# A change to a kernel

A Trainium2 kernel in raw Bass. Each change is traced through the code before it is run; then its result is given, and at the end why.

## The inputs

From the reference program:

~~~python
kernel_name = 'mk_seq_postln_d1_jaxref_r4_0fdc2e'
_drawn_inputs = setup_inputs
def setup_inputs(seed: int=0):
    np.random.seed(seed)
    _w = jnp.asarray
    def _L0_attn_setup():
        import jax, jax.numpy as jnp
        import numpy as np
        LN_EPS = 1e-05
        def _phi(x):
            return jax.nn.elu(x) + 1.0
        key = jax.random.key(seed)
        ks = jax.random.split(key, 5)
        B, N, D = (4, 2048, 256)
        s = 1.0 / np.sqrt(D)
        return {'H': jax.random.normal(ks[0], (B, N, D), dtype=jnp.float32), 'W_qkv': jax.random.normal(ks[1], (3 * D, D), dtype=jnp.float32) * s, 'b_qkv': jax.random.normal(ks[2], (3 * D,), dtype=jnp.float32) * 0.01, 'W_proj': jax.random.normal(ks[3], (D, D), dtype=jnp.float32) * s, 'b_proj': jax.random.normal(ks[4], (D,), dtype=jnp.float32) * 0.01, 'gamma': jnp.ones((D,), dtype=jnp.float32), 'beta': jnp.zeros((D,), dtype=jnp.float32)}
    _L0_attn_in = _L0_attn_setup()
    def _L0_ffn_setup():
        import jax, jax.numpy as jnp
        import numpy as np
        B, S, H = (4, 512, 256)
        E = 8
        GS = 2
        NG = E // GS
        F = int(H * 4 * (2.0 / 3.0))
        key = jax.random.key(seed)
        ks = jax.random.split(key, 7)
        sc_h = 1.0 / np.sqrt(H)
        sc_f = 1.0 / np.sqrt(F)
        return {'x': jax.random.normal(ks[0], (B, S, H), dtype=jnp.float32), 'Wr': jax.random.normal(ks[1], (H, E), dtype=jnp.float32) * sc_h, 'br': jnp.zeros((E,), dtype=jnp.float32), 'W_up': jax.random.normal(ks[2], (NG, H, F), dtype=jnp.float32) * sc_h, 'b_up': jax.random.normal(ks[3], (NG, F), dtype=jnp.float32) * 0.01, 'W_down': jax.random.normal(ks[4], (E, F, H), dtype=jnp.float32) * sc_f, 'b_down': jax.random.normal(ks[5], (E, H), dtype=jnp.float32) * 0.01}
    _L0_ffn_in = _L0_ffn_setup()
    _d = {'L0_attn_H': _L0_attn_in['H'], 'L0_attn_W_qkv': _L0_attn_in['W_qkv'], 'L0_attn_b_qkv': _L0_attn_in['b_qkv'], 'L0_attn_W_proj': _L0_attn_in['W_proj'], 'L0_attn_b_proj': _L0_attn_in['b_proj'], 'L0_attn_gamma': _L0_attn_in['gamma'], 'L0_attn_beta': _L0_attn_in['beta'], 'L0_ffn_Wr': _L0_ffn_in['Wr'], 'L0_ffn_br': _L0_ffn_in['br'], 'L0_ffn_W_up': _L0_ffn_in['W_up'], 'L0_ffn_b_up': _L0_ffn_in['b_up'], 'L0_ffn_W_down': _L0_ffn_in['W_down'], 'L0_ffn_b_down': _L0_ffn_in['b_down']}
    _x0 = _d['L0_attn_H']
    _d['L0_attn_H'] = jax.random.normal(jax.random.fold_in(jax.random.key(seed), 1), (1, 4096, 256), dtype=_x0.dtype)
    del _x0
    return _d
def setup_inputs(seed=0):
    import zlib
    import numpy as np
    out = dict(_drawn_inputs(seed))
    spreads = {'L0_attn_gamma': (1.0, 0.2), 'L0_attn_beta': (0.0, 0.1), 'L0_ffn_br': (0.0, 0.1)}
    factors = {'L0_ffn_b_up': 25.214, 'L0_ffn_b_down': 8.0}
    for name, (base, spread) in spreads.items():
        noise = np.random.default_rng([zlib.crc32(name.encode()), seed]).standard_normal(out[name].shape)
        drawn = base * np.exp(spread * noise) if base else spread * noise
        out[name] = jnp.asarray(drawn.astype(out[name].dtype))
    for name, factor in factors.items():
        out[name] = (out[name] * factor).astype(out[name].dtype)
    return out
~~~

## The kernel

This version passes the check below. Parts that the changes do not touch are left out, as marked.

~~~python
from contextlib import ExitStack
import numpy as np
import concourse.bass as bass
from concourse import mybir
P = 128
ALU = mybir.AluOpType
ACT = mybir.ActivationFunctionType
AX = mybir.AxisListType
F32 = mybir.dt.float32
BF16 = mybir.dt.bfloat16
I32 = mybir.dt.int32
N = 4096
D = 256
C = D // P
HEADS = 16
HD = D // HEADS
HH = HEADS // C
TB = 4
BLK = TB * P
NT = N // P
NB = NT // TB
E = 8
GS = 2
G = E // GS
F = int(D * 4 * (2.0 / 3.0))
FT = -(-F // P)
FR = F - (FT - 1) * P
KSEL = N // E
KT = KSEL // P
# ... lines 30 to 37 stand in the diff
LATE = E - GS
# ... lines 39 to 44 stand in the diff
C_TILE = C_FOUR + KT
C_PART = C_TILE + NT
C_HALF = C_PART + 1
# ... lines 48 to 53 left out
R_ALL = R_BR + E
PER = N // 2 // P
PARTS = 3
HALF = PER // TB
def constants():
    p = np.arange(P)
# ... lines 60 to 67 stand in the diff
    c[:, C_TILE:C_TILE + NT] = np.arange(NT)
    c[:, C_PART] = p
    c[:, C_HALF:C_HALF + 2 * TB] = -0.5
# ... lines 71 to 78 stand in the diff
            return ctx.enter_context(nc.sbuf_tensor(name, shape, dt))
        def sem(name):
            return ctx.enter_context(nc.semaphore(name))
        table = nc.dram_tensor("table", [N, ROW], F32, kind="Internal").ap()
# ... lines 83 to 89 stand in the diff
        wr_s = sb("wr_s", [P, C, E])
        bq_s = sb("bq_s", [P, C])
        bv_s = sb("bv_s", [1, D])
        bup_s = sb("bup_s", [P, G, FT])
        h_all = sb("h_all", [P, NT, HC])
        ht_all = sb("ht_all", [P, C, N])
        heads = sb("heads", [P, NT, D])
        early = heads[:].rearrange("p t d -> p (t d)")
        ht_ring = early[:, 0:2 * C * BLK].rearrange("p (a c n) -> p a c n", a=2, c=C)
        kx, kneg, kexp = (early[:, at * D:(at + 4) * D].rearrange("p (a d) -> p a d", a=2) for at in (8, 12, 16))
        key = early[:, 20 * D:28 * D].rearrange("p (a u d) -> p a u d", a=4, u=2)
# ... lines 101 to 104 left out
        qrel = sb("qrel", [P, C, BLK])
        qexp = sb("qexp", [P, C, BLK])
# ... lines 107 to 120 left out
        bp_left = sb("bp_left", [P, D])
        bp_parts = sb("bp_parts", [PARTS * 32, D], BF16)
        pick_parts = sb("pick_parts", [PARTS * 32, P], BF16)
# ... lines 124 to 158 stand in the diff
        idp = sb("idp", [P, 2 * KT])
        idx = sb("idx", [P, E, KT], I32)
        gate = sb("gate", [P, E, KT])
        wup_s = sb("wup_s", [P, C, F])
        wdn_s = sb("wdn_s", [P, FT, D])
        xg = sb("xg", [P, 2, KT, ROW])
        xgt = sb("xgt", [P, C, KSEL])
        yb = sb("yb", [P, KT, D])
        y_late = early[:, 0:KT * D].rearrange("p (j d) -> p j d", j=KT)
# ... lines 168 to 174 stand in the diff
        s_stood = sem("s_stood")
        s_keyw = sem("s_keyw")
        s_rows = sem("s_rows")
        s_wts = sem("s_wts")
# ... lines 179 to 219 left out
        s_lg = sem("s_lg")
        s_soft = sem("s_soft")
        s_exp = sem("s_exp")
# ... lines 223 to 233 stand in the diff
        s_pickmm = sem("s_pickmm")
        s_slot = sem("s_slot")
        s_spare = sem("s_spare")
        s_iotas = sem("s_iotas")
# ... lines 238 to 240 left out
        s_hot = sem("s_hot")
# ... lines 242 to 269 left out
        ident = cs[:, C_ID:C_ID + P]
        table_t = table.rearrange("(s p) c -> p s c", p=P)
# ... lines 272 to 313 left out
        def _(sp):
# ... lines 315 to 355 left out
            def store(m, u):
                stand(sp, s_x1, TB * m + (u + 1 + TB))
                tile = TB * m + u
                sp.dma_start(table_t[:, bass.ds(tile, 1), 0:D], x1[:, u:u + 1, :]).then_inc(s_x1out[u], 16)
                sp.dma_start(ysum_t[:, bass.ds(tile, 1), :], x1[:, u:u + 1, :]).then_inc(s_x1out[u], 16)
            def regroup(row, t):
                sp.dma_start(att[:, t % TB:t % TB + 1, :], heads[:, bass.ds(row, 1), :]).then_inc(s_attin[t % TB], 16)
            def move(n, t, kind):
# ... lines 364 to 366 left out
                if has_row(kind, t, 0) and not (kind in ("begin", "again") if t == 0 else kind in ("attended", "last")):
                    if t == 1 and kind in ("begin", "again"):
                        sp.wait_ge(s_att, (PER if kind == "begin" else NT) + 2)
                    stand(sp, s_turnmm, row)
                    regroup(row + 3, t + 3)
# ... lines 372 to 380 stand in the diff
                    load_up(e // GS)
                sp.wait_ge(s_dmm, KT * e)
                load_down(e)
# ... lines 384 to 386 left out
            for b in range(NB):
                tiles = slice(b * TB, (b + 1) * TB)
                sp.dma_start(h_all[:, tiles, 0:D], ysum_t[:, tiles, :]).then_inc(s_yin[b], 16)
            def store_block(b):
                tiles = slice(b * TB, (b + 1) * TB)
# ... lines 392 to 395 left out
            sp.wait_ge(s_dmm, KT * (E - 1))
# ... lines 397 to 408 left out
        def _(pe):
            def keys(i, j, kind):
                bank = j % 2
                if has(kind, j, 0):
# ... lines 413 to 415 left out
                    for u in range(2):
                        for c in range(C):
                            at = (2 * (j % 2) + u) * P
                            mm = pe.matmul(ps[:, bank, u * D:(u + 1) * D], ht_ring[:, j // 2, c, at:at + P],
                                           wqkv_s[:, c, D:2 * D], start=(c == 0), stop=(c == C - 1))
                    mm.then_inc(s_kmm, 1)
                if has(kind, j, 2):
# ... lines 423 to 429 left out
                    for u in range(2):
                        for c in range(C):
                            begins = kind == "first" and back == 0 and u == 0
                            ends_ = kind == "drain" and j == 1 and u == 1
                            mm = pe.matmul(ps[:, 2 + c, 0:HC], key[:, back % 4, u, c * P:(c + 1) * P],
# ... lines 435 to 437 left out
            def queries(n, m):
                for c in range(C):
                    mm = pe.matmul(ps[:, m, :], wqkv_s[:, c, m * P:(m + 1) * P], ht_all[:, c, bass.ds(n * BLK, BLK)],
# ... lines 441 to 454 left out
            for c in range(C):
                mm = pe.transpose(ps[0:1, 5, c * P:(c + 1) * P], kh[:, c, D:D + 1], ident)
            mm.then_inc(s_khtmm, 1)
            pe.wait_ge(s_kht, 2)
            for c in range(C):
                half = slice(c * P, (c + 1) * P)
# ... lines 461 to 463 left out
                mm = pe.matmul(ps[:, 6, half], k1row[:, half], bv_s[:, half], start=False, stop=True)
            mm.then_inc(s_kvmm, 1)
            def turn_tiles(n, t, kind):
# ... lines 467 to 470 left out
                if has_row(kind, t, 0):
# ... lines 472 to 477 left out
                    for c in range(C):
                        mm = pe.transpose(ps[:, 4, c * P:(c + 1) * P], source[:, c * P:(c + 1) * P], ident)
                    turns = 1
                if has_row(kind, t, 5):
                    pe.wait_ge(s_x1, row - 4 + TB)
                    for c in range(C):
                        mm = pe.transpose(ps[:, 4, D + c * P:D + (c + 1) * P], x1[:, (t - 5) % TB, c * P:(c + 1) * P], ident)
# ... lines 485 to 487 left out
            def tokens(n, t, kind):
                row = TB * (n - HALF) + t
                if attends(kind):
# ... lines 491 to 493 left out
                    for c in range(C):
                        mm = pe.matmul(ps[:, 2 + t % 2, c * (P + HH):(c + 1) * (P + HH)], qt[:, c, t * P:(t + 1) * P],
# ... lines 496 to 499 left out
                if has_row(kind, t, 6):
                    pe.wait_ge(s_turned, row + 1)
                    for c in range(C):
                        mm = pe.matmul(ps[:, 7, bass.ds((row - 6) * E, E)], turned[:, (t - 1) % TB, C + c, :], wr_s[:, c, :],
                                       start=(c == 0), stop=(c == C - 1))
                    mm.then_inc(s_lmm, 1)
                if has_row(kind, t, 1):
                    pe.wait_ge(s_turned, row + 1)
                    pe.wait_ge(s_zg, row)
                    bank = ps[:, 5 + (t - 1) % 2, 0:D]
                    pe.matmul(bank, pick_parts[:], bp_parts[:], start=True, stop=False)
                    for c in range(C):
                        mm = pe.matmul(bank, turned[:, (t - 1) % TB, c, :], wp_s[:, c, :], start=False, stop=(c == C - 1))
                    mm.then_inc(s_zmm, 1)
# ... lines 514 to 518 left out
                if kind == "begin" and t == 0:
                    turn_tiles(n, t, kind)
# ... lines 521 to 541 stand in the diff
                    mm = pe.matmul(ps[:, 6, 0:2 * KT], hot[:, :, s], pay[:, s].rearrange("p w k -> p (w k)"),
                                   start=(s == 0), stop=(s == NT - 1))
                mm.then_inc(s_idmm, 1)
            def turn(e):
                if e:
                    pe.wait_ge(s_gat[e % 2], 16 * KT * (e // 2 + e % 2))
                for k in range(KT):
                    if e == 0:
                        pe.wait_ge(s_first[k], 16)
                    for c in range(C):
                        mm = pe.transpose(ps[:, 2 + c, k * P:(k + 1) * P], xg[:, e % 2, k, c * P:(c + 1) * P], ident)
                mm.then_inc(s_xtmm, 1)
            def expert(e):
                last = e == E - 1
# ... lines 556 to 558 left out
                for f in range(FT):
                    width = P if f < FT - 1 else FR
                    pe.wait_ge(s_mid, e * FT + (f + 1))
                    for c in range(C):
# ... lines 563 to 569 stand in the diff
                pe.wait_ge(s_wdn, 32 * e + 32)
                for j in range(KT):
                    if last:
                        bank = (4, 5, 2, 3)[j]
                    else:
                        bank = 4 + j % 2
                    if not last or j < 2:
                        pe.wait_ge(s_y, e * KT + (j + 1))
                    for f in range(FT):
                        rows_ = P if f < FT - 1 else FR + 1
                        if j == 0:
                            pe.wait_ge(s_mid, e * FT + (f + 3))
# ... lines 582 to 590 stand in the diff
        @block.vector
        def _(dve):
            dve.memset(h_all[:, :, D:HC], 1.0).then_inc(s_ones, 1)
            dve.sem_inc(s_kx, 2)
            def keys(i, j, kind):
                if has(kind, j, 0):
# ... lines 597 to 599 left out
                    dve.tensor_tensor(kx[:, j % 2, :].rearrange("p (u d) -> p u d", u=2),
                                      ps[:, j % 2, :].rearrange("p (u d) -> p u d", u=2),
                                      rw[:, R_BK:R_BK + D].unsqueeze(1).to_broadcast([P, 2, D]), ALU.add).then_inc(s_kx, 1)
# ... lines 603 to 617 left out
            done = 1
            for part in range(1, PARTS):
                at = slice(32 * part, 32 * part + 32)
# ... lines 621 to 629 left out
            def make_q(n, half):
# ... lines 631 to 633 left out
                dve.scalar_tensor_tensor(out=qt[:, :, cols], in0=qexp[:, :, cols], scalar=1.0, in1=qrel[:, :, cols],
                                         op0=ALU.min, op1=ALU.add).then_inc(s_q, 1)
# ... lines 636 to 639 left out
            dve.wait_ge(s_wts, 16 * 9)
            for c in range(C):
                dve.tensor_scalar(kvk[:, c, P:P + HH], cs[:, C_HEAD8:C_HEAD8 + HH], kh[:, c, D:D + 1], None, ALU.mult)
# ... lines 643 to 648 left out
            dve.tensor_tensor(kvk[:, :, 0:P], ps[:, 6, 0:D].rearrange("p (c v) -> p c v", c=C),
                              cs[:, C_HEAD:C_HEAD + P].unsqueeze(1).to_broadcast([P, C, P]), ALU.mult).then_inc(s_kv, 1)
# ... lines 651 to 657 stand in the diff
                    u = (t - 3) % TB
                    dve.wait_ge(s_rs, tile - 2)
# ... lines 660 to 664 left out
                    dve.scalar_tensor_tensor(out=us[:, u, :], in0=zg[:, u, :], scalar=rstd[:, (t - 2) % TB, 0:1],
                                             in1=h_all[:, bass.ds(tile - 3, 1), 0:D].rearrange("p a d -> p (a d)"),
                                             op0=ALU.mult, op1=ALU.add).then_inc(s_us, 1)
                    dve.wait_ge(s_us, tile - 2)
                    dve.bn_stats(st[:, 1, :], us[:, u, :]).then_inc(s_st2, 1)
                if attends(kind):
                    dve.wait_ge(s_amm, TB * n + (t + 1))
                    bank = ps[:, 2 + t % 2, 0:C * (P + HH)].rearrange("p (c w) -> p c w", c=C)
                    dve.tensor_scalar(den[:, t].rearrange("p (c h) -> p c h", c=C), bank[:, :, P:P + HH], 1e-6, None,
# ... lines 674 to 687 left out
                if attends(kind):
# ... lines 689 to 691 left out
                    dve.tensor_tensor(heads[:, PER * w:PER * (w + 1), :].rearrange("p (c h) (j d) -> p c h j d", c=C, j=PER)[:, :, :, j, :].rearrange("p c h j d -> p c h (j d)"),
                                      bank[:, :, 0:P].rearrange("p c (h d) -> p c h d", h=HH),
                                      rden[:, t, :].rearrange("p (c h) -> p c h", c=C).unsqueeze(3).to_broadcast([P, C, HH, HD]),
                                      ALU.mult).then_inc(s_att, 1)
                if prefetches(kind) and t >= TB // 2:
                    make_q(n + 1, t - TB // 2)
                if has_row(kind, t, 1):
                    dve.wait_ge(s_mv, tile)
                    dve.scalar_tensor_tensor(out=zg[:, u, :], in0=z_bank, scalar=mv[:, t, 0, 0:1], in1=rw[:, R_GAMMA:R_GAMMA + D],
                                             op0=ALU.subtract, op1=ALU.mult).then_inc(s_zg, 1)
# ... lines 702 to 704 left out
            wide = [P, NT, E]
            dve.wait_ge(s_lmm, NT)
            dve.tensor_tensor(lg[:], ps[:, 7, 0:NT * E].rearrange("p (s e) -> p s e", e=E),
                              rw[:, R_BR:R_BR + E].unsqueeze(1).to_broadcast([P, NT, E]), ALU.add).then_inc(s_lg, 1)
# ... lines 709 to 788 stand in the diff
                dve.wait_ge(s_idp, e + 1)
                dve.scalar_tensor_tensor(out=idx[:, e, :], in0=idp[:, 0:KT], scalar=float(P), in1=idp[:, KT:2 * KT],
                                         op0=ALU.mult, op1=ALU.add).then_inc(s_idx, 1)
            def gates(e):
                if e == 0:
                    for j in range(KT):
                        dve.wait_ge(s_first[j], 16)
                else:
# ... lines 797 to 815 stand in the diff
                if first:
                    dve.wait_ge(s_fmv, first)
                for t in range(count):
                    dve.bn_stats(fst[:, t, :], row(t)).then_inc(s_fst, 1)
                for t in range(count):
# ... lines 821 to 825 left out
            def late_sum(e, j, out_):
                bank = (4, 5, 2, 3)[j] if e == E - 1 else 4 + j % 2
                dve.wait_ge(s_dmm, KT * e + (j + 1))
                dve.scalar_tensor_tensor(out=out_[:, j, :], in0=ps[:, bank, 0:D], scalar=gate[:, e, j:j + 1],
                                         in1=y_late[:, j, :], op0=ALU.mult, op1=ALU.add).then_inc(s_y, 1)
# ... lines 831 to 852 left out
        def _(act):
# ... lines 854 to 867 left out
            def tokens(n, t, kind):
                tile = TB * (n - HALF) + t
                first = 0 if has_row(kind, t, 0) else C
                last = 2 * C if has_row(kind, t, 5) else C
                if first < last:
                    act.wait_ge(s_turnmm, tile + 1)
                    act.copy(turned[:, t, first:last, :].rearrange("p c k -> p (c k)"), ps[:, 4, first * P:last * P]).then_inc(s_turned, 1)
                if has_row(kind, t, 4):
                    act.wait_ge(s_shift2, tile - 3)
                    act.wait_ge(s_x1out[t], 32 * (n - HALF))
                    act.activation(x1[:, t, :], us[:, t, :], ACT.Identity, bias=shift2[:, (t - 1) % TB:(t - 1) % TB + 1],
# ... lines 879 to 884 left out
            act.wait_ge(s_wts, 16 * 9)
            for m in range(C):
# ... lines 887 to 895 stand in the diff
                    act.copy(xgt[:, c, :], ps[:, 2 + c, :]).then_inc(s_xt, 1)
            def up(e, f):
                width = P if f < FT - 1 else FR
                act.wait_ge(s_umm, FT * e + (f + 1))
                act.activation(mid[0:width, f, :], ps[0:width, f % 2, :], ACT.Silu,
                               bias=bup_s[0:width, e // GS, f:f + 1]).then_inc(s_mid, 1)
            def expert(e):
                for f in range(FT):
                    up(e, f)
                turn(e + 1)
            act.sem_inc(s_mid, 2)
            turn(0)
            for e in range(LATE):
                expert(e)
            def normed(tile, out_, in_):
# ... lines 911 to 928 left out
        def _(pool):
            def tokens(n, t, kind):
                tile = TB * (n - HALF) + t
                first = 0 if has_row(kind, t, 1) else 1
                last = 2 if has_row(kind, t, 3) else 1
                if first < last:
                    if last == 2:
# ... lines 936 to 938 left out
                    pool.tensor_tensor(ve[:, t, first:last], mv[:, t, first:last, 1], cs[:, C_EPS:C_EPS + last - first],
                                       ALU.add).then_inc(s_ve, 1)
                    if last == 2:
                        pool.tensor_tensor(nm[:, t:t + 1], mv[:, t, 1, 0:1], cs[:, C_NEG:C_NEG + 1], ALU.mult).then_inc(s_nm, 1)
                    pool.wait_ge(s_ve, tile)
                    pool.tensor_tensor(rstd[:, t, first:last], ve[:, t, first:last], cs[:, C_HALF:C_HALF + last - first],
                                       ALU.pow).then_inc(s_rs, 1)
                if last == 2:
# ... lines 947 to 952 stand in the diff
                pool.wait_ge(s_khmm, pair + 1)
                pool.tensor_tensor(tiles, tiles, tiles, ALU.add).then_inc(s_x2late, 1)
                pool.wait_ge(s_x2late, 2 * (pair - NT // 2 + 4) + 1)
                pool.tensor_tensor(tiles, tiles, rw[:, R_BETA:R_BETA + D].unsqueeze(1).to_broadcast([P, 2, D]),
                                   ALU.add).then_inc(s_x2late, 1)
            pool.wait_ge(s_wts, 16 * 9)
# ... lines 959 to 965 stand in the diff
                    pool.wait_ge(s_gate, e - 1)
                pool.wait_ge(s_idx, e + 1)
                for j in range(KT):
                    pool.indirect_dma_start(out=xg[:, e % 2, j, :], out_offset=None, in_=table[:, :],
                                            in_offset=bass.IndirectOffsetOnAxis(ap=idx[:, e, j:j + 1], axis=0)).then_inc(s_gat[e % 2] if e else s_first[j], 16)
            def add_rows(e):
                pool.wait_ge(s_y, KT * e + (KT + 2))
                for j in range(KT):
                    pool.indirect_dma_start(out=ysum[:, :], out_offset=bass.IndirectOffsetOnAxis(ap=idx[:, e, j:j + 1], axis=0),
                                            in_=yb[:, j, :], in_offset=None, compute_op=ALU.add).then_inc(s_add, 16)
# ... lines 976 to 983 left out
            def factors(first, count):
                at = slice(first, first + count)
# ... lines 986 to 1023 left out
def kernel(L0_attn_H, L0_attn_W_qkv, L0_attn_b_qkv, L0_attn_W_proj, L0_attn_b_proj, L0_attn_gamma, L0_attn_beta,
# ... lines 1025 to 1032 left out
    cst, steps = constants()
# ... lines 1034 to 1056 left out
        args.append(nc.dram_tensor(name, a.shape, mybir.dt.from_np(a.dtype), kind="ExternalInput").ap())
# ... lines 1058 to 1061 left out
~~~

## The check

Each version is built for the chip and then run in the instruction-level simulator with its race detector on. The run must end, and the outputs must be finite and agree with the reference within bounds. A version can fail by a data race, a semaphore race, a deadlock, NaN or inf, wrong values, a read of memory that it has not written, or a refusal by the build. The simulator fills memory that was never written with NaN and refuses most reads of bytes that still belong to an earlier tile.

## Change 1, to the kernel above

~~~diff
--- before.py
+++ after.py
@@ -30,8 +30,8 @@
 EPS = 1e-5
 ROW = D + E
 HC = D + 2
+EH = E // 2
 CH = 2 * P
-NCH = N // CH
 BITS = 30
 RB = 2
 ROUNDS = BITS // RB
@@ -39,6 +39,14 @@
 NORMS = NT + GS * KT
 CAND = (1 << RB) - 1
 HIGH = (BITS - 16) // RB
+LANES = CAND + 2
+ABOVE = float(1 << 17)
+RB2 = 3
+ROUNDS2 = BITS // RB2
+CAND2 = (1 << RB2) - 1
+S_SIGN, S_LIMIT, S_ROUND = 0, LANES, LANES + CAND
+S_STEP2 = S_ROUND + 2 * LANES * (ROUNDS + 2)
+S_ALL = S_STEP2 + ROUNDS2 * CAND2
 C_ID, C_HEAD, C_SAME, C_BEFORE, C_IOTA = (P * i for i in range(5))
 C_HEAD8 = 5 * P
 C_FOUR = C_HEAD8 + HH
@@ -60,8 +68,10 @@
     c = np.zeros((P, C_ALL), np.float32)
     c[:, C_ID:C_ID + P] = np.eye(P)
     c[:, C_HEAD:C_HEAD + P] = p[:, None] // HD == p // HD
-    c[:, C_SAME:C_SAME + P] = p[:, None] % E == p % E
-    c[:, C_BEFORE:C_BEFORE + P] = (p[:, None] % E == p % E) & (p[:, None] < p)
+    tile = p // EH
+    order = tile % PER * 2 + tile // PER
+    c[:, C_SAME:C_SAME + P] = p[:, None] % EH == p % EH
+    c[:, C_BEFORE:C_BEFORE + P] = (p[:, None] % EH == p % EH) & (order[:, None] < order)
     c[:, C_IOTA:C_IOTA + P] = p
     c[:, C_HEAD8:C_HEAD8 + HH] = p[:, None] // HD == np.arange(HH)
     c[:, C_FOUR:C_FOUR + KT] = np.arange(KT)
@@ -71,8 +81,17 @@
     c[:, C_EPS:C_EPS + 2 * TB] = EPS
     c[:, C_NEG:C_NEG + 2 * TB] = -1.0
     c[:, C_PICK:C_PICK + P] = ((p % 32 == 0) & (p // 32 < PARTS))[:, None]
-    steps = [j << (BITS - RB * (r + 1)) for r in range(ROUNDS) for j in range(1, CAND + 1)]
-    return c, np.tile(np.array(steps, np.int32), (P, 1))
+    sign = [1.0] * (CAND + 1) + [-1.0]
+    steps = sign + [KSEL - 0.5] * (CAND - 1) + [2.0 * KSEL - N - 1.0]
+    for base, bits in ((0, BITS - 16), (1, 16)):
+        for r in range(bits // RB + 1):
+            step = 1 << (bits - RB * (r + 1)) if r < bits // RB else 0
+            start = base if r == 0 else 0
+            steps += [step * g for g in sign]
+            steps += [start + step * q for q in range(CAND + 1)] + [0.5 - start - step * CAND]
+    second = [j << (BITS - RB2 * (r + 1)) for r in range(ROUNDS2) for j in range(1, CAND2 + 1)]
+    line = np.concatenate([np.array(steps, np.float32), np.array(second, np.int32).view(np.float32)])
+    return c, np.tile(line, (P, 1))
 def build(nc, x, xt, xtq, wqkv, bq, bv, wp, rows, wr, wup, bup, wdn, cst, steps, out):
     with ExitStack() as ctx:
         def sb(name, shape, dt=F32):
@@ -83,7 +102,7 @@
         ysum = nc.dram_tensor("ysum", [N, D], F32, kind="Internal").ap()
         ps = ctx.enter_context(nc.psum_tensor("ps", [P, 8, 512], F32))
         cs = sb("cs", [P, C_ALL])
-        stp = sb("stp", [P, ROUNDS * CAND], I32)
+        stp = sb("stp", [P, S_ALL])
         rw = sb("rw", [P, R_ALL])
         wqkv_s = sb("wqkv_s", [P, C, 3 * D])
         wp_s = sb("wp_s", [P, C, D])
@@ -124,35 +143,44 @@
         lg = sb("lg", [P, NT, E])
         mx = sb("mx", [P, NT])
         sm = sb("sm", [P, NT])
-        prob = sb("prob", [P, NT, E])
-        sv = sb("sv", [P, CH])
-        cand = sb("cand", [P, CAND], I32)
-        thr = sb("thr", [P, 1 + CAND])
+        shifted = sb("shifted", [P, NT, E])
+        prob = sb("prob", [P, 2, NT, EH])
+        search = qrel[:].rearrange("p c n -> p (c n)").rearrange("p (a n) -> p a n", n=P)
+        high_i, low_i = (search[:, a, :].bitcast(I32) for a in range(2))
+        high, low, over, low_key, signs = (search[:, a, :] for a in range(2, 7))
+        junk = qexp[:].rearrange("p c n -> p (c n)").rearrange("p (a n) -> p a n", n=P)
+        cand = sb("cand", [P, LANES])
+        ahead = sb("ahead", [P, LANES])
+        kept = sb("kept", [P, CAND])
+        level = sb("level", [P, 1])
         cnt = sb("cnt", [P, CAND], BF16)
+        sv2 = sb("sv2", [P, P])
+        cand2 = sb("cand2", [P, CAND2], I32)
+        thr2 = sb("thr2", [P, 1 + CAND2])
+        cnt2 = sb("cnt2", [P, CAND2], BF16)
+        junk2 = sb("junk2", [P, CAND2, P], BF16)
         totals = sb("totals", [P, 2], BF16)
         same = sb("same", [P, P], BF16)
         before = sb("before", [P, P], BF16)
-        sv_high = sb("sv_high", [P, CH], BF16)
-        junk = sb("junk", [P, CAND, CH])
-        junk_high = junk[:].rearrange("p a n -> p (a n)")[:, 0:CAND * CH // 2].bitcast(BF16).rearrange("p (a n) -> p a n", n=CH)
-        chosen = sb("chosen", [P, CH])
-        place = sb("place", [P, CH])
-        above = sb("above", [P, CH])
-        equal = sb("equal", [P, CH])
-        nabove = sb("nabove", [P, CH])
-        nequal = sb("nequal", [P, CH])
+        chosen = sb("chosen", [P, P])
+        place = sb("place", [P, P])
+        above = sb("above", [P, P])
+        equal = sb("equal", [P, P])
+        nabove = sb("nabove", [P, P])
+        nequal = sb("nequal", [P, P])
         capped = junk[:, 0, :]
         taken = junk[:, 1, :]
         ends = sb("ends", [P, 4])
         need = sb("need", [P, 1])
-        slot_i = sb("slot_i", [P, CH], I32)
-        part_i = sb("part_i", [P, CH], I32)
+        slot_i = sb("slot_i", [P, P], I32)
+        part_i = sb("part_i", [P, P], I32)
         part_f = sb("part_f", [P, E, NT], BF16)
-        four_i = sb("four_i", [P, CH], I32)
-        four_f = sb("four_f", [P, CH])
+        four_i = sb("four_i", [P, P], I32)
+        four_f = sb("four_f", [P, E, NT])
         dead = ht_all[:].rearrange("p c n -> p (c n)")
         mid = dead[:, 0:FT * KSEL].rearrange("p (f k) -> p f k", f=FT)
         hot = dead[:, FT * KSEL:FT * KSEL + NT * P // 2].bitcast(BF16).rearrange("p (k s) -> p k s", s=NT)
+        iotas = sb("iotas", [P, P, NT], BF16)
         spare = sb("spare", [P, 1])
         eq4 = sb("eq4", [P, NT, KT])
         pay = sb("pay", [P, NT, 2, KT], BF16)
@@ -168,7 +196,6 @@
         y_last = early[:, 6 * KT * D:7 * KT * D].rearrange("p (j d) -> p j d", j=KT)
         o_late = early[:, KT * D:3 * KT * D].rearrange("p (k j d) -> p k j d", k=GS, j=KT)
         stats = early[:, 3 * KT * D:4 * KT * D]
-        iotas = early[:, 4 * KT * D:4 * KT * D + P * NT // 2].bitcast(BF16).rearrange("p (k s) -> p k s", s=NT)
         fst = stats[:, 0:TB * 6].rearrange("p (t s) -> p t s", t=TB)
         fmv = stats[:, 32:32 + 2 * NORMS].rearrange("p (t s) -> p t s", s=2)
         fve, frs, fmr, fnm = (stats[:, at:at + NORMS] for at in range(32 + 2 * NORMS, 32 + 6 * NORMS, NORMS))
@@ -223,11 +250,20 @@
         s_prob = sem("s_prob")
         s_probout = sem("s_probout")
         s_svmm = sem("s_svmm")
-        s_thr = sem("s_thr")
-        s_kept = sem("s_kept")
+        s_high = sem("s_high")
+        s_low = sem("s_low")
+        s_key_low = sem("s_key_low")
         s_cand = sem("s_cand")
-        s_high = sem("s_high")
+        s_ahead = sem("s_ahead")
+        s_level = sem("s_level")
         s_cnt = sem("s_cnt")
+        s_sign = sem("s_sign")
+        s_sv2 = sem("s_sv2")
+        s_thr2 = sem("s_thr2")
+        s_cand2 = sem("s_cand2")
+        s_cnt2 = sem("s_cnt2")
+        s_tot2 = sem("s_tot2")
+        s_kept2 = sem("s_kept2")
         s_tot = sem("s_tot")
         s_sel = sem("s_sel")
         s_pick = sem("s_pick")
@@ -372,9 +408,10 @@
             for t in range(TB):
                 sp.sem_inc(s_x1out[t], 32)
             tile_steps(sp, move)
-            sp.wait_ge(s_prob, 1)
-            with nc.allow_non_contiguous_dma(reason="eight probabilities a token"):
-                sp.dma_start(table_t[:, :, D:ROW], prob[:]).then_inc(s_probout, 16)
+            for h in range(2):
+                sp.wait_ge(s_prob, h + 1)
+                with nc.allow_non_contiguous_dma(reason="four probabilities a token"):
+                    sp.dma_start(table_t[:, :, D + EH * h:D + EH * (h + 1)], prob[:, h]).then_inc(s_probout, 16)
             for e in range(1, E - 1):
                 if e % GS == 0:
                     sp.wait_ge(s_umm, FT * e)
@@ -521,21 +558,26 @@
             pe.wait_ge(s_kv, 1)
             pe.wait_ge(s_parts, 8)
             tile_steps(pe, tokens)
-            pe.wait_ge(s_prob, 1)
             for h in range(2):
-                mm = pe.transpose(ps[:, 0, h * P:(h + 1) * P], prob[:, h * NCH:(h + 1) * NCH, :].rearrange("p i e -> p (i e)"), ident)
-            mm.then_inc(s_svmm, 1)
-            with pe.Fori(0, ROUNDS // 5) as turn:
-                for k in range(5):
-                    pe.wait_ge(s_cnt, 5 * turn + (k + 1))
-                    pe.matmul(ps[:, 1, 0:CAND], same[:], cnt[:], start=True, stop=True).then_inc(s_tot, 1)
-            pe.wait_ge(s_sel, 1)
-            pe.matmul(ps[:, 1, 0:1], same[:], totals[:, 0:1], start=True, stop=True)
-            pe.matmul(ps[:, 1, 1:3], before[:], totals[:], start=True, stop=True).then_inc(s_tot, 1)
-            pe.wait_ge(s_pick, 11)
-            for h in range(2):
-                mm = pe.transpose(ps[:, 0, h * P:(h + 1) * P], place[:, h * P:(h + 1) * P], ident)
-            mm.then_inc(s_pickmm, 1)
+                pe.wait_ge(s_prob, h + 1)
+                pe.transpose(ps[:, 0, h * P:(h + 1) * P], prob[:, h].rearrange("p s e -> p (s e)"), ident).then_inc(s_svmm, 1)
+            for r in range(ROUNDS):
+                pe.wait_ge(s_cnt, r + 1)
+                pe.wait_ge(s_sign, r + 1)
+                pe.matmul(ps[:, 1, 0:CAND], same[:], cnt[:], start=True, stop=True).then_inc(s_tot, 1)
+            def totals_of(h):
+                pe.wait_ge(s_sel, h + 1)
+                bank = 7 if h else 1
+                pe.matmul(ps[:, bank, 0:1], same[:], totals[:, 0:1], start=True, stop=True)
+                pe.matmul(ps[:, bank, 1:3], before[:], totals[:], start=True, stop=True).then_inc(s_tot, 1)
+            def places_of(h):
+                pe.wait_ge(s_pick, 11 * h + 11)
+                pe.transpose(ps[:, 7 if h else 0, CH:CH + P], place[:], ident).then_inc(s_pickmm, 1)
+            def count_second(r):
+                pe.wait_ge(s_cnt2, r + 1)
+                pe.matmul(ps[:, 7, 0:CAND2], same[:], cnt2[:], start=True, stop=True).then_inc(s_tot2, 1)
+            totals_of(0)
+            places_of(0)
             def lists(e):
                 pe.wait_ge(s_hot, e + 1)
                 for s in range(NT):
@@ -563,7 +605,13 @@
                         mm = pe.matmul(ps[0:width, f % 2, :], wup_s[:, c, f * P:f * P + width], xgt[:, c, :],
                                        start=(c == 0), stop=(c == C - 1))
                     mm.then_inc(s_umm, 1)
-                if e + 2 < E:
+                    if e < 2 and f in (3, FT - 1):
+                        count_second(2 + 4 * e + f // 4)
+                    if e == 2 and f == 1:
+                        totals_of(1)
+                    if e == 2 and f == 3:
+                        places_of(1)
+                if e + 2 < E and e != 2:
                     lists(e + 2)
                 if not last:
                     turn(e + 1)
@@ -582,9 +630,15 @@
                         mm = pe.matmul(ps[:, bank, 0:D], mid[0:rows_, f, j * P:(j + 1) * P], wdn_s[0:rows_, f, :],
                                        start=(f == 0), stop=(f == FT - 1))
                     mm.then_inc(s_dmm, 1)
+                    if e < 2 and j % 2:
+                        count_second(4 + 4 * e + j // 2)
+                    if e == 2 and j == 0:
+                        lists(4)
             lists(0)
+            for r in range(2):
+                count_second(r)
+            turn(0)
             lists(1)
-            turn(0)
             pe.wait_ge(s_midone, 1)
             for e in range(E):
                 expert(e)
@@ -651,7 +705,7 @@
             dve.tensor_copy(pick_parts[:], cs[0:PARTS * 32, C_PICK:C_PICK + P]).then_inc(s_parts, 1)
             dve.tensor_copy(same[:], cs[:, C_SAME:C_SAME + P])
             dve.tensor_copy(before[:], cs[:, C_BEFORE:C_BEFORE + P])
-            dve.memset(thr[:], 0.0).then_inc(s_thr, 1)
+            dve.memset(thr2[:], 0.0).then_inc(s_thr2, 1)
             def tokens(n, t, kind):
                 tile = TB * (n - HALF) + t
                 if has_row(kind, t, 3):
@@ -709,80 +763,123 @@
             dve.wait_ge(s_lg, 1)
             dve.tensor_reduce(mx[:], lg[:], AX.X, ALU.max).then_inc(s_soft, 1)
             dve.wait_ge(s_soft, 1)
-            dve.tensor_tensor(prob[:], lg[:], mx[:].unsqueeze(2).to_broadcast(wide), ALU.subtract).then_inc(s_soft, 1)
+            dve.tensor_tensor(shifted[:], lg[:], mx[:].unsqueeze(2).to_broadcast(wide), ALU.subtract).then_inc(s_soft, 1)
             dve.memset(mid[0:64, FT - 1, :], 1.0).then_inc(s_midone, 1)
             dve.wait_ge(s_exp, 1)
             dve.tensor_reduce(sm[:], lg[:], AX.X, ALU.add).then_inc(s_soft, 1)
             dve.wait_ge(s_soft, 3)
             dve.reciprocal(mx[:], sm[:]).then_inc(s_soft, 1)
             dve.wait_ge(s_soft, 4)
-            dve.tensor_tensor(prob[:], lg[:], mx[:].unsqueeze(2).to_broadcast(wide), ALU.mult).then_inc(s_prob, 1)
+            for h in range(2):
+                dve.tensor_tensor(prob[:, h], lg[:, :, EH * h:EH * (h + 1)], mx[:].unsqueeze(2).to_broadcast([P, NT, EH]),
+                                  ALU.mult).then_inc(s_prob, 1)
             dve.wait_ge(s_svmm, 1)
-            dve.tensor_copy(sv[:], ps[:, 0, 0:CH]).then_inc(s_high, 1)
+            bits = ps[:, 0, 0:P].bitcast(I32)
+            dve.tensor_scalar(high_i, bits, 16, None, ALU.arith_shift_right).then_inc(s_high, 1)
             dve.wait_ge(s_high, 1)
-            dve.tensor_copy(sv_high[:], sv[:].bitcast(BF16).rearrange("p (n h) -> p n h", h=2)[:, :, 1]).then_inc(s_cand, 1)
-            def search(r, values, out_):
-                dve.wait_ge(s_thr, r + 1)
-                dve.tensor_tensor(cand[:], thr[:, 0:1].bitcast(I32).to_broadcast([P, CAND]), stp[:, bass.ds(r * CAND, CAND)],
-                                  ALU.bitwise_or).then_inc(s_cand, 1)
-                dve.wait_ge(s_cand, r + 2)
-                for q in range(CAND):
-                    last = dve.tensor_scalar(out_[:, q, :], values, cand[:, q:q + 1].bitcast(F32), 0.0, ALU.is_ge, ALU.add,
+            dve.tensor_copy(high, high_i).then_inc(s_high, 1)
+            dve.wait_ge(s_high, 2)
+            def count(r, values, at):
+                for q in range(CAND - 1):
+                    last = dve.tensor_scalar(junk[:, q, :], values, at[:, 1 + q:2 + q], 0.0, ALU.is_ge, ALU.add,
                                              accum_out=cnt[:, q:q + 1])
                 last.then_inc(s_cnt, 1)
+            def step_on(r, line, at):
+                now = S_ROUND + 2 * LANES * line
+                dve.scalar_tensor_tensor(out=ahead[:], in0=stp[:, S_SIGN:S_SIGN + LANES], scalar=at[:, 0:1],
+                                         in1=stp[:, now + 3 * LANES:now + 4 * LANES], op0=ALU.mult, op1=ALU.add).then_inc(s_ahead, 1)
                 dve.wait_ge(s_tot, r + 1)
-                dve.scalar_tensor_tensor(out=thr[:, 1:1 + CAND], in0=ps[:, 1, 0:CAND], scalar=KSEL - 0.5,
-                                         in1=cand[:].bitcast(F32), op0=ALU.is_ge, op1=ALU.mult).then_inc(s_kept, 1)
-                dve.wait_ge(s_kept, r + 1)
-                dve.tensor_reduce(thr[:, 0:1], thr[:], AX.X, ALU.max).then_inc(s_thr, 1)
+                dve.scalar_tensor_tensor(out=kept[:], in0=ps[:, 1, 0:CAND], scalar=1.0, in1=stp[:, S_LIMIT:S_LIMIT + CAND],
+                                         op0=ALU.mult, op1=ALU.is_ge, accum_out=level[:]).then_inc(s_level, 1)
+                dve.wait_ge(s_ahead, r + 1)
+                dve.wait_ge(s_level, r + 1)
+                dve.scalar_tensor_tensor(out=cand[:], in0=stp[:, now:now + LANES], scalar=level[:, 0:1], in1=ahead[:],
+                                         op0=ALU.mult, op1=ALU.add).then_inc(s_cand, 1)
+                dve.wait_ge(s_cand, r + 1)
+            def start_of(line):
+                now = S_ROUND + 2 * LANES * line + LANES
+                return stp[:, now:now + LANES]
             for r in range(HIGH):
-                search(r, sv_high[:], junk_high)
-            with dve.Fori(0, (ROUNDS - HIGH) // 4) as turn:
-                for k in range(4):
-                    search(4 * turn + (k + HIGH), sv[:], junk)
-            dve.wait_ge(s_thr, ROUNDS + 1)
-            dve.tensor_scalar(above[:], sv[:], thr[:, 0:1], 0.0, ALU.is_gt, ALU.add, accum_out=totals[:, 0:1]).then_inc(s_pick, 1)
-            dve.tensor_scalar(equal[:], sv[:], thr[:, 0:1], 0.0, ALU.is_equal, ALU.add, accum_out=totals[:, 1:2]).then_inc(s_sel, 1)
-            dve.wait_ge(s_pick, 1)
-            dve.tensor_tensor_scan(nabove[:], above[:], above[:], 0.0, ALU.add, ALU.max).then_inc(s_pick, 1)
-            dve.wait_ge(s_sel, 1)
-            dve.tensor_tensor_scan(nequal[:], equal[:], equal[:], 0.0, ALU.add, ALU.max).then_inc(s_pick, 1)
-            dve.wait_ge(s_tot, ROUNDS + 1)
-            dve.tensor_copy(ends[:, 0:3], ps[:, 1, 0:3]).then_inc(s_pick, 1)
-            dve.wait_ge(s_pick, 4)
-            dve.tensor_scalar(ends[:, 3:4], ends[:, 0:1], -1.0, float(KSEL), ALU.mult, ALU.add).then_inc(s_pick, 1)
-            dve.wait_ge(s_pick, 5)
-            dve.tensor_tensor(need[:], ends[:, 3:4], ends[:, 2:3], ALU.subtract).then_inc(s_pick, 1)
-            dve.tensor_scalar(capped, nequal[:], ends[:, 2:3], ends[:, 3:4], ALU.add, ALU.min).then_inc(s_pick, 1)
-            dve.wait_ge(s_pick, 6)
-            dve.scalar_tensor_tensor(out=taken, in0=nequal[:], scalar=need[:, 0:1], in1=equal[:],
-                                     op0=ALU.is_le, op1=ALU.mult).then_inc(s_pick, 1)
-            dve.wait_ge(s_pick, 7)
-            dve.scalar_tensor_tensor(out=place[:], in0=nabove[:], scalar=ends[:, 1:2], in1=capped,
-                                     op0=ALU.add, op1=ALU.add).then_inc(s_pick, 1)
-            dve.wait_ge(s_pick, 8)
-            dve.tensor_tensor(chosen[:], taken, above[:], ALU.add).then_inc(s_pick, 1)
-            dve.wait_ge(s_pick, 10)
-            dve.tensor_tensor(place[:], place[:], chosen[:], ALU.mult).then_inc(s_pick, 1)
-            dve.wait_ge(s_pickmm, 1)
-            dve.tensor_scalar(slot_i[:], ps[:, 0, 0:CH], -1.0, None, ALU.add).then_inc(s_slot, 1)
-            dve.wait_ge(s_slot, 1)
-            dve.tensor_scalar(part_i[:], slot_i[:], KT.bit_length() - 1, None, ALU.arith_shift_right).then_inc(s_slot, 1)
-            dve.tensor_scalar(four_i[:], slot_i[:], KT - 1, None, ALU.bitwise_and).then_inc(s_slot, 1)
-            dve.wait_ge(s_slot, 3)
-            dve.tensor_copy(part_f[:], part_i[:].rearrange("p (s e) -> p e s", e=E)).then_inc(s_slot, 1)
-            dve.tensor_copy(four_f[:], four_i[:]).then_inc(s_slot, 1)
-            dve.wait_ge(s_slot, 5)
+                at = cand[:] if r else start_of(0)
+                count(r, high, at)
+                if r == 0:
+                    dve.tensor_scalar(low_i, bits, 65535, None, ALU.bitwise_and).then_inc(s_low, 1)
+                if r == 1:
+                    dve.wait_ge(s_low, 1)
+                    dve.tensor_scalar(low, low_i, 1.0, None, ALU.add).then_inc(s_low, 1)
+                step_on(r, r, at)
+            dve.tensor_scalar(over, high, cand[:, 0:1], ABOVE, ALU.is_gt, ALU.mult).then_inc(s_key_low, 1)
+            dve.wait_ge(s_low, 2)
+            dve.scalar_tensor_tensor(out=low_key, in0=high, scalar=cand[:, 0:1], in1=low,
+                                     op0=ALU.is_equal, op1=ALU.mult).then_inc(s_key_low, 1)
+            dve.wait_ge(s_key_low, 2)
+            dve.tensor_tensor(low_key, low_key, over, ALU.add).then_inc(s_key_low, 1)
+            dve.wait_ge(s_key_low, 3)
+            for r in range(HIGH, ROUNDS):
+                at = cand[:] if r > HIGH else start_of(HIGH + 1)
+                count(r, low_key, at)
+                step_on(r, r + 1, at)
+            def choose(h, values, level_):
+                done, bank = 11 * h, 7 if h else 1
+                dve.tensor_scalar(above[:], values, level_, 0.0, ALU.is_gt, ALU.add, accum_out=totals[:, 0:1]).then_inc(s_pick, 1)
+                dve.tensor_scalar(equal[:], values, level_, 0.0, ALU.is_equal, ALU.add, accum_out=totals[:, 1:2]).then_inc(s_sel, 1)
+                dve.wait_ge(s_pick, done + 1)
+                dve.tensor_tensor_scan(nabove[:], above[:], above[:], 0.0, ALU.add, ALU.max).then_inc(s_pick, 1)
+                dve.wait_ge(s_sel, h + 1)
+                dve.tensor_tensor_scan(nequal[:], equal[:], equal[:], 0.0, ALU.add, ALU.max).then_inc(s_pick, 1)
+                dve.wait_ge(s_tot, ROUNDS + h + 1)
+                dve.tensor_copy(ends[:, 0:3], ps[:, bank, 0:3]).then_inc(s_pick, 1)
+                dve.wait_ge(s_pick, done + 4)
+                dve.tensor_scalar(ends[:, 3:4], ends[:, 0:1], -1.0, float(KSEL), ALU.mult, ALU.add).then_inc(s_pick, 1)
+                dve.wait_ge(s_pick, done + 5)
+                dve.tensor_tensor(need[:], ends[:, 3:4], ends[:, 2:3], ALU.subtract).then_inc(s_pick, 1)
+                dve.tensor_scalar(capped, nequal[:], ends[:, 2:3], ends[:, 3:4], ALU.add, ALU.min).then_inc(s_pick, 1)
+                dve.wait_ge(s_pick, done + 6)
+                dve.scalar_tensor_tensor(out=taken, in0=nequal[:], scalar=need[:, 0:1], in1=equal[:],
+                                         op0=ALU.is_le, op1=ALU.mult).then_inc(s_pick, 1)
+                dve.wait_ge(s_pick, done + 7)
+                dve.scalar_tensor_tensor(out=place[:], in0=nabove[:], scalar=ends[:, 1:2], in1=capped,
+                                         op0=ALU.add, op1=ALU.add).then_inc(s_pick, 1)
+                dve.wait_ge(s_pick, done + 8)
+                dve.tensor_tensor(chosen[:], taken, above[:], ALU.add).then_inc(s_pick, 1)
+                dve.wait_ge(s_pick, done + 10)
+                dve.tensor_tensor(place[:], place[:], chosen[:], ALU.mult).then_inc(s_pick, 1)
+                done, bank, half = 5 * h, 7 if h else 0, slice(EH * h, EH * (h + 1))
+                dve.wait_ge(s_pickmm, h + 1)
+                dve.tensor_scalar(slot_i[:], ps[:, bank, CH:CH + P], -1.0, None, ALU.add).then_inc(s_slot, 1)
+                dve.wait_ge(s_slot, done + 1)
+                dve.tensor_scalar(part_i[:], slot_i[:], KT.bit_length() - 1, None, ALU.arith_shift_right).then_inc(s_slot, 1)
+                dve.tensor_scalar(four_i[:], slot_i[:], KT - 1, None, ALU.bitwise_and).then_inc(s_slot, 1)
+                dve.wait_ge(s_slot, done + 3)
+                dve.tensor_copy(part_f[:, half, :], part_i[:].rearrange("p (s e) -> p e s", e=EH)).then_inc(s_slot, 1)
+                dve.tensor_copy(four_f[:, half, :], four_i[:].rearrange("p (s e) -> p e s", e=EH)).then_inc(s_slot, 1)
+                dve.wait_ge(s_slot, done + 5)
+            choose(0, low_key, cand[:, 0:1])
+            def guess(r):
+                dve.wait_ge(s_thr2, r + 1)
+                at = S_STEP2 + r * CAND2
+                dve.tensor_tensor(cand2[:], thr2[:, 0:1].bitcast(I32).to_broadcast([P, CAND2]), stp[:, at:at + CAND2].bitcast(I32),
+                                  ALU.bitwise_or).then_inc(s_cand2, 1)
+                dve.wait_ge(s_cand2, r + 1)
+                for q in range(CAND2):
+                    last = dve.tensor_scalar(junk2[:, q, :], sv2[:], cand2[:, q:q + 1].bitcast(F32), 0.0, ALU.is_ge, ALU.add,
+                                             accum_out=cnt2[:, q:q + 1])
+                last.then_inc(s_cnt2, 1)
+            def settle(r):
+                dve.wait_ge(s_tot2, r + 1)
+                dve.scalar_tensor_tensor(out=thr2[:, 1:1 + CAND2], in0=ps[:, 7, 0:CAND2], scalar=KSEL - 0.5,
+                                         in1=cand2[:].bitcast(F32), op0=ALU.is_ge, op1=ALU.mult).then_inc(s_kept2, 1)
+                dve.wait_ge(s_kept2, r + 1)
+                dve.tensor_reduce(thr2[:, 0:1], thr2[:], AX.X, ALU.max).then_inc(s_thr2, 1)
             def spread(e):
                 shape = [P, NT, KT]
                 part = part_f[:, e:e + 1, :]
-                four = four_f[:].rearrange("p (s e) -> p s e", e=E)[:, :, e:e + 1]
-                dve.tensor_tensor(eq4[:], four.to_broadcast(shape),
+                dve.tensor_tensor(eq4[:], four_f[:, e, :].unsqueeze(2).to_broadcast(shape),
                                   cs[:, C_FOUR:C_FOUR + KT].unsqueeze(1).to_broadcast(shape), ALU.is_equal).then_inc(s_eq4, 1)
                 dve.wait_ge(s_eq4, e + 1)
                 dve.tensor_tensor(pay[:, :, 0, :], eq4[:], cs[:, C_TILE:C_TILE + NT].unsqueeze(2).to_broadcast(shape), ALU.mult)
                 dve.tensor_scalar(pay[:, :, 1, :], eq4[:], cs[:, C_PART:C_PART + 1], None, ALU.mult)
-                dve.tensor_tensor(hot, part.to_broadcast([P, P, NT]), iotas, ALU.is_equal).then_inc(s_hot, 1)
+                dve.tensor_tensor(hot, part.to_broadcast([P, P, NT]), iotas[:], ALU.is_equal).then_inc(s_hot, 1)
             def numbers(e):
                 dve.wait_ge(s_idmm, e + 1)
                 dve.tensor_copy(idp[:], ps[:, 6, 0:2 * KT]).then_inc(s_idp, 1)
@@ -797,19 +894,42 @@
                     dve.wait_ge(s_gat[e % 2], 16 * KT * (e // 2 + e % 2))
                 dve.tensor_copy(gate[:, e, :].unsqueeze(2), xg[:, e % 2, :, D + e:D + e + 1]).then_inc(s_gate, 1)
             def expert(e):
-                spread(e + 2)
-                numbers(e + 2)
-                gates(e + 1)
+                if e == 2:
+                    dve.wait_ge(s_thr2, ROUNDS2 + 1)
+                    choose(1, sv2[:], thr2[:, 0:1])
+                    gates(e + 1)
+                    spread(e + 2)
+                else:
+                    spread(e + 2)
+                    if e < 2:
+                        for r in range(2 + 4 * e, 4 + 4 * e):
+                            guess(r)
+                            settle(r)
+                    numbers(e + 2)
+                    gates(e + 1)
                 dve.wait_ge(s_ybfree, e + 2)
                 for j in range(KT):
+                    if e < 2 and j % 2:
+                        guess(4 + 4 * e + j // 2)
                     dve.wait_ge(s_dmm, KT * e + (j + 1))
                     dve.tensor_scalar(yb[:, j, :], ps[:, 4 + j % 2, 0:D], gate[:, e, j:j + 1], None, ALU.mult).then_inc(s_y, 1)
+                    if e == 2 and j == 0:
+                        numbers(e + 2)
+                    if e < 2 and j % 2:
+                        settle(4 + 4 * e + j // 2)
             dve.sem_inc(s_y, 2)
             dve.wait_ge(s_iotas, 1)
-            for e in range(2):
-                spread(e)
-                numbers(e)
+            spread(0)
+            numbers(0)
+            dve.wait_ge(s_svmm, 2)
+            dve.tensor_copy(sv2[:], ps[:, 0, P:CH]).then_inc(s_sv2, 1)
+            dve.wait_ge(s_sv2, 1)
+            for r in range(2):
+                guess(r)
+                settle(r)
+            spread(1)
             gates(0)
+            numbers(1)
             for e in range(LATE):
                 expert(e)
             def moments(first, row, count):
@@ -887,9 +1007,23 @@
                 queries(0, m)
             tile_steps(act, tokens)
             act.wait_ge(s_soft, 2)
-            act.activation(lg[:], prob[:], ACT.Exp).then_inc(s_exp, 1)
-            act.copy(iotas, cs[:, C_IOTA:C_IOTA + P].unsqueeze(2).to_broadcast([P, P, NT])).then_inc(s_iotas, 1)
+            act.activation(lg[:], shifted[:], ACT.Exp).then_inc(s_exp, 1)
             act.activation(spare[:], cs[:, C_PART:C_PART + 1], ACT.Silu).then_inc(s_spare, 1)
+            for r in range(ROUNDS):
+                if r in (0, HIGH):
+                    now = S_ROUND + 2 * LANES * (0 if r == 0 else HIGH + 1) + LANES
+                    at = stp[:, now:now + LANES]
+                else:
+                    at = cand[:]
+                if r == 0:
+                    act.wait_ge(s_high, 2)
+                elif r == HIGH:
+                    act.wait_ge(s_key_low, 3)
+                else:
+                    act.wait_ge(s_cand, r)
+                with nc.allow_low_precision(reason="even whole numbers to 256"):
+                    act.activation(signs, high if r < HIGH else low_key, ACT.Sign, bias=at[:, LANES - 1:LANES],
+                                   accum_out=cnt[:, CAND - 1:CAND]).then_inc(s_sign, 1)
             def turn(e):
                 act.wait_ge(s_xtmm, e + 1)
                 for c in range(C):
@@ -947,6 +1081,8 @@
                     pool.wait_ge(s_nm, tile - 2)
                     pool.wait_ge(s_rs, tile)
                     pool.tensor_tensor(shift2[:, t:t + 1], nm[:, t:t + 1], rstd[:, t, 1:2], ALU.mult).then_inc(s_shift2, 1)
+            pool.wait_ge(s_wts, 16 * 9)
+            pool.tensor_copy(iotas[:], cs[:, C_IOTA:C_IOTA + P].unsqueeze(2).to_broadcast([P, P, NT])).then_inc(s_iotas, 1)
             pool.wait_ge(s_rows, 16)
             for pair in range(NT // 2 - 4, NT // 2):
                 tiles = h_all[:, 2 * pair:2 * pair + 2, 0:D]
@@ -959,7 +1095,7 @@
             tile_steps(pool, tokens)
             for t in range(TB):
                 pool.wait_ge(s_x1out[t], 32 * NB + 32)
-            pool.wait_ge(s_probout, 16)
+            pool.wait_ge(s_probout, 32)
             def gather(e):
                 if e >= 2:
                     pool.wait_ge(s_xtmm, e - 1)
~~~

### Trace

1. Hunks in order, without judgement.
   - Constants: `EH`=4, `LANES`=5, `ROUNDS`=15, `HIGH`=7, `RB2`=3, `ROUNDS2`=10, `CAND2`=7, and offsets into `stp`.
   - `constants()`: `C_SAME`/`C_BEFORE` for 128 rows of (tile, expert), and a float/int mixed step line.
   - Buffers: `stp` and `cand` retyped to F32; `prob` [P,2,NT,EH]; `search`/`junk` laid over `qrel`/`qexp`; new `ahead`, `level`, `sv2`, `junk2`; `iotas` moved out of `early`.
   - Semaphores: second-search set, `s_sign`, `s_ahead`, `s_level`, `s_key_low`.
   - sync: two table stores. tensor: split transposes into bank 0, unrolled rounds in bank 1, second search in bank 7, reordered `lists`/`turn`.
   - vector: new first search, `choose`, `guess`/`settle`, changed `expert`. scalar: Sign counts. gpsimd: `iotas` copy and `s_probout` 32.

2. Does the step table index correctly? The sign list has 3+1+1=5 entries and the limits 2+1=3, so `S_ROUND`=8. The lines number (7+1)+(8+1)=17=`ROUNDS + 2`, ten floats each, and `S_STEP2`=178. The second list has 70 entries, so `S_ALL`=248, the line length. The largest integer is 7<<27, a finite float pattern.

3. Does the search arithmetic hold? A probability is at most 1.0, whose high half is 16256, below 2^14. Round 0 uses `start_of(0)`: candidates 0, 4096, 8192, 12288, with lane 4 equal to 0.5-12288. Sign(high+lane 4) is never 0, and its sum is 2*count-N, so the limit `2.0 * KSEL - N - 1.0` matches count >= KSEL. `step_on(0, 0, at)` adds the next line's start (`now+3*LANES`) to sign*base, then step*level. At r=6 the next line is 7, with step 0, so `cand[:, 0]` is the final high half. For r=7 the line is 8, base 1; at r=14 it is line 15, and line 16 exists. Low keys run 1..65536 and `ABOVE` is 131072. The arithmetic closes, provided `accum_out=level[:]` on `scalar_tensor_tensor` adds. The Trainium skill does not say which operation that accumulator uses.

4. Can vector and scalar collide in `cnt` or `cand`? Vector writes columns 0 and 1, scalar column 2. The tensor engine waits both `s_cnt, r + 1` and `s_sign, r + 1`. `cand` is rewritten only after `s_tot, r + 1`, hence after scalar's read. Scalar's next round waits `s_cand, r`, which follows the matmul's read of `cnt`. At r=7 it waits `s_key_low, 3`. Bank 1 is rewritten only after both counts of the next round, which follow the read of the previous totals. These are ordered.

5. Bank 0, the split transposes. Old code wrote both halves and incremented once, after the second. New code:
   `pe.wait_ge(s_prob, h + 1)` then `pe.transpose(ps[:, 0, h * P:(h + 1) * P], ...).then_inc(s_svmm, 1)`.
   Trip h=0 writes bank 0 columns 0..127 and brings `s_svmm` to 1. Trip h=1 waits `s_prob` 2 and writes bank 0 columns 128..255, all 128 partitions.
   Vector issues both `prob` writes, then `dve.wait_ge(s_svmm, 1)` and `dve.tensor_scalar(high_i, bits, 16, ...)` with `bits = ps[:, 0, 0:P]`. What orders that read against the second transpose? `s_svmm` 1 comes from the first. The only wait for `s_svmm, 2` is before the `sv2` copy, much later. In the other direction, the second transpose waits only for `s_prob` 2, from an instruction before the read. No edge exists either way.

6. Are disjoint columns enough? The Trainium skill's PSUM page says that a TensorE write and a VectorE read in one bank and quadrant at the same time raise a collision even at disjoint columns, and tells authors to guard by bank × quadrant. Both accesses span all quadrants of bank 0. Is an overlap likely in time? `s_prob` 2 comes when the second product completes, and that releases the transpose; the vector read starts right behind the same product. They start practically together. The bytes themselves are disjoint, so a byte-only check would miss it. The later read `low_i` at r=0 follows `high`'s copy and is also not ordered by a semaphore until the first `s_tot`.

7. Other bank 0 uses. `places_of(0)` writes columns 256..383 after `s_pick` 11, when vector's reads are over. The `sv2` copy comes after `s_svmm` 2; the tensor engine cannot reach `expert(0)`'s bank 0 writes before `count_second(0)`, which needs `sv2`. Both are ordered.

8. Do the second-search rounds pair? Startup: rounds 0, 1 on both engines, with `lists(0)` before and `lists(1)` after. For e=0, f=3 and f=5 give rounds 2, 3, and vector loops `range(2, 4)`; j=1, 3 give 4, 5. For e=1: 6, 7 and then 8, 9. Ten rounds bring `s_thr2` to 11, which `dve.wait_ge(s_thr2, ROUNDS2 + 1)` needs. Round 4: `guess(4)` precedes the wait for `s_dmm` 2, and the tensor engine does j=1 then `count_second(4)`; `settle(4)` follows. No cycle there.

9. Expert 2. Vector runs `choose(1)`; the tensor engine serves `totals_of(1)` at f=1 and `places_of(1)` at f=3. `s_pick` reaches 22 from 11 increments per call, `s_tot` reaches 17, `s_slot` is offset by 5. `gates(3)` needs gather 3, whose indices came from `numbers(3)` in expert 1. `spread(4)` brings `s_hot` to 5; `lists(4)` runs after j=0, and `numbers(4)` after the first `yb`. For j=1 the tensor engine needs `s_y` 10, already there from 8+2; j=2 needs 11, from that `yb`. No deadlock. Bank 7 alternates by waits.

10. Reuse. `totals` and `place` are rewritten in `choose(1)` after the tensor reads through `s_tot` 16 and `s_pickmm` 1. `part_f` and `four_f` halves are disjoint, and experts 4..7 read the half written by `choose(1)`. `search` has 1024/128=8 slices, seven used, first written after the last `make_q`. `iotas` is written by gpsimd after `s_wts`, and vector waits `s_iotas`; neither operand is PSUM.

11. Table stores: `prob[:, h]` goes to columns D+4h..; gpsimd waits for the whole 32 before gathering, so shared increments do no harm. SBUF: `iotas` adds 8 KiB, while old `junk`, `sv` and the halved arrays give back roughly as much; the net is about 3 KiB. The total cannot be formed, as declarations are left out.

12. Weighing. The counts, the table and the interleaving hold. The fault met first is step 5: the second transpose writes bank 0 while vector reads bank 0, unordered on every schedule and nearly simultaneous in time. It depends on bank-level checking, since the bytes are disjoint. The lesser uncertainty is the `level` accumulator. The forecast is a PSUM bank conflict between the h=1 transpose and the `high_i` read.

Verdict before the run: it fails with a data race (chance of passing: 38 in 100).

### Result

The version failed with a data race.

~~~text
PsumBankConflict: PSUM bank conflict (core 0): DVE READ(ps) and the earlier PE WRITE(ps) both use PSUM bank 0, partitions 0-31, and nothing orders them: the earlier instruction is PE instruction #526 and engine DVE is only synchronized with PE instructions through #525.
Prior Instruction I-1367 :  PE Matmult wait:S[s_prob]>=2 out=[dt.float32@ps_set+128:[[4096, 128], [1, 128]]] in=[dt.float32@cs_set:[[837, 128], [1, 128]], dt.float32@prob_set+128:[[256, 128], [1, 128]]] start_tensor_calc=True stop_tensor_calc=True is_transpose=True tile_size=(128, 128) tile_position=(0, 0)  update:S[s_svmm]++1
Current Instruction I-3096 : DVE TensorScalarPtr wait:S[s_svmm]>=1 out=[dt.int32@qrel_set:[[1024, 128], [1, 128]]] in=[dt.int32@ps_set:[[4096, 128], [1, 128]], 16] op0=AluOpType.arith_shift_right reverse0=False op1=AluOpType.bypass reverse1=False apply_transpose=False is_tensor_scalar_addr=False is_scalar_tensor_tensor=False is_tensor_tensor_scan=False negate_second_output=False  update:S[s_high]++1
~~~

## Trying a fix

Step 5 found it. The DVE READ, I-3096, is the `high_i` shift with `s_svmm` at 1; the PE WRITE, I-1367, is instruction #526, the h=1 transpose at `ps_set+128`. DVE is synchronized only through #525, the h=0 transpose. The read must wait for both.

~~~diff
--- before.py
+++ after.py
@@ -774,5 +774,5 @@
                 dve.tensor_tensor(prob[:, h], lg[:, :, EH * h:EH * (h + 1)], mx[:].unsqueeze(2).to_broadcast([P, NT, EH]),
                                   ALU.mult).then_inc(s_prob, 1)
-            dve.wait_ge(s_svmm, 1)
+            dve.wait_ge(s_svmm, 2)
             bits = ps[:, 0, 0:P].bitcast(I32)
             dve.tensor_scalar(high_i, bits, 16, None, ALU.arith_shift_right).then_inc(s_high, 1)
~~~

With a count of 2, both transposes precede every vector read of bank 0; the tensor engine next writes that bank in `places_of(0)`, behind `s_pick` 11. No cycle arises, since the second transpose needs only `s_prob` 2, raised before the wait. The later wait for 2 becomes redundant. What remains is what the first fault may hide: the accumulator of `level`, the left-out uses of the buffers, and the SBUF reuse. These keep the chance well below certainty. Chance of passing: 79 in 100.

The patched version passed the check.

The pass confirms that waiting for 2 removes the conflict; the patched version was not run on a chip. The patch cures the fault. It gives up the overlap of the second transpose with the start of the first search. A separate bank for the second half, with the `sv2` copy reading it there, might keep that. The forecast's "every vector read of bank 0" is too wide: the reads in `keys` come before both transposes.

## Why change 1 failed

The rule comes from the Trainium skill's PSUM page: two engines may not touch one bank and 32-partition quadrant at once, even at disjoint columns.

In the earlier kernel both transposes came before the single `mm.then_inc(s_svmm, 1)`, so a wait for 1 covered both.

A chip would be harmed if the two overlap: the page measured `PSUM_COLLISION` and mostly wrong data for colliding reads. Overlap is likely here (not run).

The trace in hindsight. Steps 5 and 6 decided it.

Step 7 is false where it says `places_of(0)` writes "when vector's reads are over". Two bank 0 reads still follow in the failing version: the `slot_i` operation, ordered by `s_pickmm`, and the `sv2` copy, which vector issues after it. The ordering conclusion stands.

The recounts of 248 table entries, 22 for `s_pick`, 17 for `s_tot`, 11 for `s_thr2` and about 3 KiB of growth hold.

The patched version keeps `accum_out=level[:]` and the same buffers, so step 3's accumulator doubt and step 11's space doubt, which rested on left-out declarations, are settled for the simulator and build only.

To carry over. When one semaphore increment after several TensorE writes into a PSUM bank is split into one per write, check that each access by another engine is still ordered, before or after, against every one of those writes that shares its bank and 32-partition quadrant, not just the write to the columns it reads.
